# A change to a kernel

A Trainium2 kernel in Tile. Each change is traced through the code before it is run; then its result is given, and at the end why.

## The inputs

From the reference program:

~~~python
kernel_name = 'mk_adaln_d1_jaxref_r4_f4c4b8'
_drawn_inputs = setup_inputs
def setup_inputs(seed: int=0):
    np.random.seed(seed)
    _w = jnp.asarray
    def _L0_attn_setup():
        import jax, jax.numpy as jnp
        import numpy as np
        B, N, D_IN, D_OUT, H = (2, 512, 256, 256, 16)
        HEAD_DIM = D_OUT // H
        key = jax.random.key(seed)
        ks = jax.random.split(key, 8)
        s = 0.02
        return {'x': jax.random.normal(ks[0], (B, N, D_IN), dtype=jnp.float32), 'Wq': jax.random.normal(ks[1], (D_IN, D_OUT), dtype=jnp.float32) * s, 'Wk': jax.random.normal(ks[2], (D_IN, D_OUT), dtype=jnp.float32) * s, 'Wv': jax.random.normal(ks[3], (D_IN, D_OUT), dtype=jnp.float32) * s, 'Wo': jax.random.normal(ks[4], (D_OUT, D_OUT), dtype=jnp.float32) * s, 'bo': jnp.zeros((D_OUT,), dtype=jnp.float32), 'w': jax.random.uniform(ks[5], (H,), dtype=jnp.float32), 'v': jax.random.uniform(ks[6], (H,), dtype=jnp.float32)}
    _L0_attn_in = _L0_attn_setup()
    def _L0_ffn_setup():
        import jax, jax.numpy as jnp
        import numpy as np
        B, S, D = (4, 1024, 256)
        DD = 4 * D
        N_EXPERTS = 8
        CAPACITY = 1.0
        LN_EPS = 1e-05
        key = jax.random.key(seed)
        ks = jax.random.split(key, 8)
        s1 = 1.0 / np.sqrt(D)
        s2 = 1.0 / np.sqrt(DD)
        return {'x': jax.random.normal(ks[0], (B, S, D), jnp.float32), 'gate_w': jax.random.normal(ks[1], (N_EXPERTS, D), jnp.float32) * 0.02, 'ln_w': jnp.ones((D,), jnp.float32), 'ln_b': jnp.zeros((D,), jnp.float32), 'fc1s': jax.random.normal(ks[2], (N_EXPERTS, DD, D), jnp.float32) * s1, 'b1s': jax.random.normal(ks[3], (N_EXPERTS, DD), jnp.float32) * s1, 'fc2s': jax.random.normal(ks[4], (N_EXPERTS, D, DD), jnp.float32) * s2, 'b2s': jax.random.normal(ks[5], (N_EXPERTS, D), jnp.float32) * s2}
    _L0_ffn_in = _L0_ffn_setup()
    _L0_c = _w((lambda *s: np.random.randn(*s).astype(np.float32) * 0.05)(2, 256))
    _L0_wmod = _w((lambda *s: np.random.randn(*s).astype(np.float32) * 0.05)(256, 6 * 256) * 256 ** (-0.5))
    _d = {'L0_attn_x': _L0_attn_in['x'], 'L0_attn_Wq': _L0_attn_in['Wq'], 'L0_attn_Wk': _L0_attn_in['Wk'], 'L0_attn_Wv': _L0_attn_in['Wv'], 'L0_attn_Wo': _L0_attn_in['Wo'], 'L0_attn_bo': _L0_attn_in['bo'], 'L0_attn_w': _L0_attn_in['w'], 'L0_attn_v': _L0_attn_in['v'], 'L0_ffn_gate_w': _L0_ffn_in['gate_w'], 'L0_ffn_ln_w': _L0_ffn_in['ln_w'], 'L0_ffn_ln_b': _L0_ffn_in['ln_b'], 'L0_ffn_fc1s': _L0_ffn_in['fc1s'], 'L0_ffn_b1s': _L0_ffn_in['b1s'], 'L0_ffn_fc2s': _L0_ffn_in['fc2s'], 'L0_ffn_b2s': _L0_ffn_in['b2s'], 'L0_c': _L0_c, 'L0_wmod': _L0_wmod}
    _x0 = _d['L0_attn_x']
    _d['L0_attn_x'] = jax.random.normal(jax.random.fold_in(jax.random.key(seed), 1), (2, 2048, 256), dtype=_x0.dtype)
    del _x0
    return _d
def setup_inputs(seed=0):
    import zlib
    import numpy as np
    out = dict(_drawn_inputs(seed))
    spreads = {'L0_attn_bo': (0.0, 0.322), 'L0_ffn_ln_w': (1.0, 0.6), 'L0_ffn_ln_b': (0.0, 2.0)}
    factors = {'L0_attn_Wq': 8.0,
     'L0_attn_Wk': 8.0,
     'L0_attn_Wv': 8.0,
     'L0_attn_Wo': 8.0,
     'L0_attn_w': 8.0,
     'L0_attn_v': 8.0,
     'L0_ffn_b1s': 49.429,
     'L0_ffn_b2s': 64.0}
    for name, (base, spread) in spreads.items():
        noise = np.random.default_rng([zlib.crc32(name.encode()), seed]).standard_normal(out[name].shape)
        drawn = base * np.exp(spread * noise) if base else spread * noise
        out[name] = jnp.asarray(drawn.astype(out[name].dtype))
    for name, factor in factors.items():
        out[name] = (out[name] * factor).astype(out[name].dtype)
    return out
~~~

## The kernel

This version passes the check below. Parts that the changes do not touch are left out, as marked.

~~~python
from contextlib import ExitStack
import concourse.bass as bass
import concourse.tile as tile
from concourse import mybir
from concourse.bass import ds, ts
from concourse.masks import make_identity
from concourse._compat import with_exitstack
FP = mybir.dt.float32
BF = mybir.dt.bfloat16
HP = mybir.dt.float16
I32 = mybir.dt.int32
AF = mybir.ActivationFunctionType
ALU = mybir.AluOpType
AX = mybir.AxisListType
PSUM = bass.MemoryType.PSUM
DRAM = bass.MemoryType.DRAM
P = 128
B = 2
N = 2048
# ... lines 20 to 27 stand in the diff
DC = D // P
E = 8
DF = 4 * D
FC = DF // P
# ... lines 32 to 37 stand in the diff
FAR = 1024.0
def bcast_rows(row: bass.AP, n: int) -> bass.AP:
    return row.rearrange("(o d) -> o d", o=1).broadcast_to([n, row.shape[0]])
def backwards(t: bass.AP, first: int, n: int) -> bass.AP:
    return bass.AP(tensor=t.tensor, offset=t.offset + first, ap=[list(t.ap[0]), [-1, n]])
def col(v: bass.AP) -> bass.AP:
    return v.rearrange("(h o) -> h o", o=1)
@with_exitstack
def adaln_block_kernel(
    ctx: ExitStack,
    tc: tile.TileContext,
    x: bass.AP,
    wq: bass.AP,
    wk: bass.AP,
    wv: bass.AP,
    wo: bass.AP,
    bo: bass.AP,
    rw: bass.AP,
    rv: bass.AP,
    gate_wT: bass.AP,
    ln_w: bass.AP,
    ln_b: bass.AP,
    fc1T: bass.AP,
    b1T: bass.AP,
    fc2T: bass.AP,
    b2: bass.AP,
    cT: bass.AP,
    wmod: bass.AP,
    out: bass.AP,
):
    nc = tc.nc
    xr = x.rearrange("b n d -> (b n) d")
    outr = out.rearrange("b n d -> (b n) d")
    cst = ctx.enter_context(tc.tile_pool(name="cst", bufs=1))
# ... lines 72 to 81 stand in the diff
    nc.scalar.dma_start(out=lnw_sb, in_=ln_w.rearrange("(c p) -> p c", p=P))
    lnb_sb = cst.tile([P, DC], FP, name="lnb_sb")
    nc.scalar.dma_start(out=lnb_sb, in_=ln_b.rearrange("(c p) -> p c", p=P))
    modr = cst.tile([P, B, 4, D], FP, name="modr")
    modc = cst.tile([P, 2, DC, B], FP, name="modc")
    gabo = cst.tile([P, B, D], FP, name="gabo")
# ... lines 88 to 134 stand in the diff
                nc.tensor.matmul(
                    pc[:, m, :], lhsT=wm[:, k, ts(m, P)], rhs=cs[:, k, :],
                    start=(k == 0), stop=(k == DC - 1),
                )
        nc.vector.tensor_copy(modc[:, 0, :, :], pc[:, 0:DC, :])
        nc.vector.tensor_scalar(modc[:, 1, :, :], pc[:, DC : 2 * DC, :], 1.0, None, ALU.add)
        for b in range(B):
            csr = mp.tile([P, DC, P], FP, name=f"csr_{b}", tag="csr", bufs=2)
            for k in range(DC):
                nc.vector.tensor_scalar(csr[:, k, :], ones_f, cs[:, k, b : b + 1], None, ALU.mult)
            for half in range(2):
                pr = ps_m.tile([P, 512], FP, name=f"pr_{b}_{half}", tag="pr")
                for k in range(DC):
                    nc.tensor.matmul(
# ... lines 149 to 158 stand in the diff
                nc.vector.tensor_scalar(sgn, g, 0.0, 2.0, ALU.is_ge, ALU.mult)
# ... lines 160 to 384 stand in the diff
    wp = ctx.enter_context(tc.tile_pool(name="wp", bufs=2))
    fp = ctx.enter_context(tc.tile_pool(name="fp", bufs=2))
    ps_r = ctx.enter_context(tc.tile_pool(name="ps_r", bufs=2, space=PSUM))
    ps_t = ctx.enter_context(tc.tile_pool(name="ps_t", bufs=2, space=PSUM))
    ps_h = ctx.enter_context(tc.tile_pool(name="ps_h", bufs=2, space=PSUM))
    ps_o = ctx.enter_context(tc.tile_pool(name="ps_o", bufs=2, space=PSUM))
    def weights(e: int):
        w1 = wp.tile([P, DC, DF], FP, name=f"w1_{e}", tag="w1")
        nc.sync.dma_start(out=w1, in_=fc1T[e].rearrange("(c p) f -> p c f", p=P))
        w2 = wp.tile([P, FC, D], FP, name=f"w2_{e}", tag="w2")
        nc.sync.dma_start(out=w2, in_=fc2T[e].rearrange("(c p) d -> p c d", p=P))
        b2b = wp.tile([P, D], FP, name=f"b2b_{e}", tag="b2b")
        nc.sync.dma_start(out=b2b, in_=bcast_rows(b2[e], P))
        return w1, w2, b2b
    b1_sb = rt.tile([P, E * FC], FP, name="b1_sb")
    nc.sync.dma_start(out=b1_sb, in_=b1T)
    red = rt.tile([P, NT], FP, name="red")
    nc.vector.tensor_reduce(red, logits, AX.X, ALU.max)
    score = rt.tile([P, NT, E], FP, name="score")
    nc.vector.tensor_tensor(
        score, logits, red.rearrange("p (t o) -> p t o", o=1).broadcast_to([P, NT, E]), ALU.subtract
    )
    nc.scalar.activation(score, score, AF.Exp)
    nc.vector.tensor_reduce(red, score, AX.X, ALU.add)
    nc.vector.reciprocal(red, red)
    nc.vector.tensor_tensor(
        score, score, red.rearrange("p (t o) -> p t o", o=1).broadcast_to([P, NT, E]), ALU.mult
    )
    nc.sync.dma_start(
        out=z_d[:, D:ZW].rearrange("(t p) e -> p t e", p=P), in_=score
    )
    sc_e = rt.tile([P, E, NT], FP, name="sc_e")
    nc.vector.tensor_copy(sc_e, score.rearrange("p t e -> p e t"))
    thr = rt.tile([P, E], I32, name="thr0", tag="thr", bufs=2)
    nc.vector.memset(thr, 0)
    for bit in range(29, -1, -1):
        cand = small.tile([P, E], I32, name=f"cand_{bit}", tag="cand")
        nc.vector.tensor_scalar(cand, thr, 1 << bit, None, ALU.bitwise_or)
        ge = small.tile([P, E, NT], FP, name=f"ge_{bit}", tag="ge")
        nc.vector.tensor_tensor(
            ge,
            sc_e,
            cand.bitcast(FP).rearrange("p (e o) -> p e o", o=1).broadcast_to([P, E, NT]),
            ALU.is_ge,
        )
        cnt = small.tile([P, E], FP, name=f"cnt_{bit}", tag="cnt")
        nc.vector.tensor_reduce(cnt, ge, AX.X, ALU.add)
        pcnt = ps_r.tile([P, E], FP, name=f"pcnt_{bit}", tag="r")
        nc.tensor.matmul(pcnt, lhsT=ones_f, rhs=cnt, start=True, stop=True)
        inc = small.tile([P, E], I32, name=f"inc_{bit}", tag="inc")
        nc.vector.tensor_scalar(inc, pcnt, float(CAP), float(1 << bit), ALU.is_ge, ALU.mult)
        nthr = rt.tile([P, E], I32, name=f"thr_{bit}", tag="thr", bufs=2)
        nc.vector.tensor_tensor(nthr, thr, inc, ALU.bitwise_or)
        thr = nthr
    SEG = 2 * E
    strict = rt.tile([P, P], BF, name="strict")
    nc.gpsimd.memset(strict, 1.0)
    nc.gpsimd.affine_select(
        out=strict, in_=strict, pattern=[[1, P]], compare_op=ALU.is_gt, fill=0.0, base=0,
        channel_multiplier=-1,
    )
    ones_b = rt.tile([P, P], BF, name="ones_b")
    nc.vector.memset(ones_b, 1.0)
    seg = rt.tile([P, SEG, NT], FP, name="seg")
    nc.vector.memset(seg, 1.0)
    nc.vector.memset(seg[:, :, 0:1], 0.0)
    iota_s = rt.tile([P, CAP], HP, name="iota_s")
    nc.gpsimd.iota(
        iota_s, pattern=[[1, CAP]], base=0, channel_multiplier=0,
        allow_small_or_imprecise_dtypes=True,
    )
    tok = rt.tile([P, NT, 2], BF, name="tok")
    nc.gpsimd.iota(
        tok[:, :, 0], pattern=[[1, NT]], base=0, channel_multiplier=0,
        allow_small_or_imprecise_dtypes=True,
    )
    nc.gpsimd.iota(
        tok[:, :, 1], pattern=[[0, NT]], base=0, channel_multiplier=1,
        allow_small_or_imprecise_dtypes=True,
    )
    thr_b = thr.bitcast(FP).rearrange("p (e o) -> p e o", o=1).broadcast_to([P, E, NT])
    hit = rt.tile([P, 2, E, NT], BF, name="hit")
# ... lines 467 to 469 left out
    p_in = ps_r.tile([P, SEG * NT], FP, name="p_in", tag="r")
    nc.tensor.matmul(p_in, lhsT=strict, rhs=hit_f, start=True, stop=True)
    p_all = ps_r.tile([P, SEG * NT], FP, name="p_all", tag="r")
    nc.tensor.matmul(p_all, lhsT=ones_b, rhs=hit_f, start=True, stop=True)
    run = rt.tile([P, SEG, NT], FP, name="run")
    run_f = run.rearrange("p s t -> p (s t)")
    nc.vector.tensor_tensor_scan(
        run_f, seg.rearrange("p s t -> p (s t)"), p_all, 0.0, ALU.mult, ALU.add
    )
    above = rt.tile([P, E, 1], FP, name="above")
    nc.vector.tensor_copy(above, run[:, 0:E, NT - 1 : NT])
    pos = rt.tile([P, 2, E, NT], FP, name="pos")
    pos_f = pos.rearrange("p k e t -> p (k e t)")
    nc.vector.tensor_tensor(pos_f, run_f, p_all, ALU.subtract)
    nc.vector.tensor_tensor(pos_f, pos_f, p_in, ALU.add)
    nc.vector.tensor_tensor(pos[:, 1], pos[:, 1], above.broadcast_to([P, E, NT]), ALU.add)
    take = rt.tile([P, E, NT], FP, name="take")
# ... lines 487 to 489 left out
    slot = rt.tile([P, E, NT], FP, name="slot")
# ... lines 491 to 525 left out
    def expert(e: int, picked, w1, w2, b2b):
        idx, second, zs = picked
        yT = fp.tile([P, DC, CAP], FP, name=f"yT_{e}", tag="yT")
        for f in range(DC):
            tr = ps_t.tile([P, NS, P], FP, name=f"trf_{e}_{f}", tag="t")
# ... lines 531 to 536 left out
        hT = fp.tile([P, FC, CAP], FP, name=f"hT_{e}", tag="hT")
# ... lines 538 to 547 left out
        for s in range(NS):
# ... lines 549 to 552 left out
            gate = fp.tile([P, D], FP, name=f"gate_{e}_{s}", tag="gate")
# ... lines 554 to 557 left out
            po = ps_o.tile([P, D], FP, name=f"pof_{e}_{s}", tag="o")
            for f in range(FC):
                nc.tensor.matmul(
                    po, lhsT=hT[:, f, ts(s, P)], rhs=w2[:, f, :],
# ... lines 562 to 586 left out
def kernel(**inputs):
# ... lines 588 to 612 left out
    for name, a in laid.items():
        a = np.ascontiguousarray(a)
        arrays[f"in_{name}_dram"] = a
        args.append(
            nc.dram_tensor(f"in_{name}_dram", a.shape, mybir.dt.from_np(a.dtype), kind="ExternalInput").ap()
        )
    args.append(nc.dram_tensor("out_0_dram", (B, N, D), FP, kind="ExternalOutput").ap())
# ... lines 620 to 623 left out
~~~

## The check

Each version is built for the chip and then run in the instruction-level simulator with its race detector on. The run must end, and the outputs must be finite and agree with the reference within bounds. A version can fail by a data race, a semaphore race, a deadlock, NaN or inf, wrong values, a read of memory that it has not written, or a refusal by the build. The simulator fills memory that was never written with NaN and refuses most reads of bytes that still belong to an earlier tile. Tile gives a tile its slot at its first write; tiles of one tag take their slots in the order in which the code first writes them, while other ready work may be reordered; a deadlock over slots is found when the kernel is built. The race detector takes semaphore waits and drains, with what follows from them, as order. Queue order serves between TensorE's matmuls and transposes, except in the row-tile case below; on another engine it does not order a compute instruction's write after an earlier compute instruction's read, whatever the distance. It also counts as data races, when nothing orders them, two engines on one PSUM bank and 32-partition quadrant, reads included; two matmuls from different row tiles of one tiling mode into one bank and quadrant; and two Pool instructions in which different Q7 cores both read or both write the same 16 partitions, the cores being counted from each operand's start partition. A wait on an engine's compute instruction covers its earlier compute instructions. Most reads of SBUF or PSUM bytes last written under another tensor's name are refused, padding included.

## Change 1, to the kernel above

~~~diff
--- before.py
+++ after.py
@@ -20,8 +20,9 @@
 D = 256
 H = 16
 HD = D // H
-G = 4
-NG = H // G
+RG = 4
+HG = 2
+VW = HD + 1
 NQ = N // P
 NT = B * NQ
 NTOK = B * N
@@ -32,6 +33,8 @@
 CAP = NTOK // E
 NS = CAP // P
 EPS = 1e-5
+TR = 64
+TH = P // TR
 RW = N + P
 ZW = D + E
 MASKED = -3.0e38
@@ -72,10 +75,15 @@
     dram = ctx.enter_context(tc.tile_pool(name="dram", bufs=1, space=DRAM))
     rhat_d = dram.tile([H, RW], FP, name="rhat_d")
     z_d = dram.tile([NTOK, ZW], FP, name="z_d")
+    q_d = [[dram.tile([P, 512], FP, name=f"q_d_{b}_{i}") for i in range(HG * 4)] for b in range(B)]
+    k_d = [[dram.tile([P, 512], FP, name=f"k_d_{b}_{i}") for i in range(HG * 4)] for b in range(B)]
+    v_d = [[dram.tile([H, 512, VW], FP, name=f"v_d_{b}_{i}") for i in range(4)] for b in range(B)]
     ident = cst.tile([P, P], FP, name="ident")
     make_identity(nc, ident)
     ones_f = cst.tile([P, P], FP, name="ones_f")
     nc.vector.memset(ones_f, 1.0)
+    mhalf = cst.tile([P, 1], FP, name="mhalf")
+    nc.vector.memset(mhalf, -0.5)
     gw_sb = cst.tile([P, DC, E], FP, name="gw_sb")
     nc.scalar.dma_start(out=gw_sb, in_=gate_wT.rearrange("(c p) e -> p c e", p=P))
     lnw_sb = cst.tile([P, DC], FP, name="lnw_sb")
@@ -88,47 +96,69 @@
     logits = cst.tile([P, NT, E], FP, name="logits")
     actx = ctx.enter_context(ExitStack())
     aw = actx.enter_context(tc.tile_pool(name="aw", bufs=1))
-    wq_sb = aw.tile([P, DC, NG * P], FP, name="wq_sb")
-    wk_sb = aw.tile([P, DC, NG * P], FP, name="wk_sb")
-    wv_sb = aw.tile([P, DC, NG * P], FP, name="wv_sb")
-    wo_sb = aw.tile([P, B, NG, D], FP, name="wo_sb")
-    def rstd_of(dst: bass.AP, var: bass.AP):
-        nc.vector.tensor_scalar(dst, var, EPS, None, ALU.add)
-        nc.scalar.activation(dst, dst, AF.Sqrt)
-        nc.vector.reciprocal(dst, dst)
-    nc.scalar.dma_start(out=wq_sb, in_=wq.rearrange("(c p) f -> p c f", p=P))
-    nc.scalar.dma_start(out=wk_sb, in_=wk.rearrange("(c p) f -> p c f", p=P))
-    nc.scalar.dma_start(out=wv_sb, in_=wv.rearrange("(c p) f -> p c f", p=P))
-    mv1 = aw.tile([P, NT, 2], FP, name="mv1")
-    rs1 = aw.tile([P, NT], FP, name="rs1")
-    with tc.tile_pool(name="xs", bufs=3) as xs:
-        for c in range(NT // 4):
-            xt = xs.tile([P, 4, D], FP, name=f"xs_{c}", tag="xs")
-            nc.sync.dma_start(
-                out=xt, in_=xr[ds(c * 512, 512), :].rearrange("(c p) d -> p c d", p=P)
-            )
-            for k in range(4):
-                st = xs.tile([P, 6], FP, name=f"st1_{c}_{k}", tag="st")
-                nc.vector.bn_stats(st, xt[:, k, :])
-                nc.vector.bn_aggr(mv1[:, 4 * c + k, :], st)
-        rstd_of(rs1, mv1[:, :, 1])
+    wq_sb = aw.tile([P, DC, D], FP, name="wq_sb")
+    wk_sb = aw.tile([P, DC, D], FP, name="wk_sb")
+    wv_sb = aw.tile([P, DC, D], FP, name="wv_sb")
+    wo_sb = aw.tile([P, B, HG, D], FP, name="wo_sb")
+    for w, w_sb in ((wq, wq_sb), (wk, wk_sb), (wv, wv_sb)):
+        for c in range(DC):
+            nc.scalar.dma_start(
+                out=w_sb[:, c, :].rearrange("p (h f) -> p h f", f=HD),
+                in_=w[ts(c, P), :].rearrange("p (h f) -> p h f", f=32)[:, :, 0:HD],
+            )
     with tc.tile_pool(name="mod", bufs=1) as mp, tc.tile_pool(
         name="ps_m", bufs=2, space=PSUM
     ) as ps_m:
+        ct = mp.tile([P, DC, B], FP, name="ct")
+        nc.sync.dma_start(out=ct, in_=cT.rearrange("(c p) b -> p c b", p=P))
+        vw = mp.tile([P, 2], FP, name="vw")
+        for h in range(H):
+            for i, s in ((0, rv), (1, rw)):
+                nc.sync.dma_start(out=vw[ts(h, P // H), i : i + 1], in_=bcast_rows(s[h : h + 1], P // H))
         wm = mp.tile([P, DC, 6 * D], FP, name="wm")
         nc.sync.dma_start(out=wm, in_=wmod.rearrange("(c p) f -> p c f", p=P))
-        ct = mp.tile([P, DC, B], FP, name="ct")
-        nc.sync.dma_start(out=ct, in_=cT.rearrange("(c p) b -> p c b", p=P))
-        wor = mp.tile([P, NG, D], FP, name="wor")
-        nc.scalar.dma_start(out=wor, in_=wo.rearrange("(g p) f -> p g f", p=P))
+        wor = mp.tile([P, HG, D], FP, name="wor")
+        for h in range(H):
+            nc.scalar.dma_start(out=wor[ts(h % 8, HD), h // 8, :], in_=wo[ds(32 * h, HD), :])
         bob = mp.tile([P, D], FP, name="bob")
-        nc.sync.dma_start(out=bob, in_=bcast_rows(bo, P))
+        nc.scalar.dma_start(out=bob, in_=bcast_rows(bo, P))
         sg = mp.tile([P, DC, B], FP, name="sg")
         nc.scalar.activation(sg, ct, AF.Exp, scale=-1.0)
         nc.vector.tensor_scalar(sg, sg, 1.0, None, ALU.add)
         nc.vector.reciprocal(sg, sg)
         cs = mp.tile([P, DC, B], FP, name="cs")
         nc.vector.tensor_tensor(cs, ct, sg, ALU.mult)
+        RC = N * H // P
+        negw = mp.tile([P, 1], FP, name="negw")
+        nc.vector.tensor_scalar(negw, vw[:, 1:2], -1.0, None, ALU.mult)
+        ev = mp.tile([P, 1], FP, name="ev")
+        nc.scalar.activation(ev, vw[:, 0:1], AF.Exp)
+        nc.vector.tensor_scalar(ev, ev, 1.0, None, ALU.add)
+        row = mp.tile([P, 1], I32, name="row")
+        nc.gpsimd.iota(row, pattern=[[0, 1]], base=0, channel_multiplier=1)
+        nc.vector.tensor_scalar(row, row, P // H - 1, None, ALU.bitwise_and)
+        first = mp.tile([P, 1], FP, name="first")
+        nc.vector.tensor_copy(first, row)
+        nc.vector.tensor_scalar(first, first, float(RC), None, ALU.mult)
+        dist = mp.tile([P, RC], FP, name="dist")
+        nc.gpsimd.iota(
+            dist, pattern=[[1, RC]], base=0, channel_multiplier=0,
+            allow_small_or_imprecise_dtypes=True,
+        )
+        nc.vector.tensor_scalar(dist, dist, first, None, ALU.add)
+        rd = mp.tile([P, RC], FP, name="rd")
+        nc.scalar.activation(rd, dist, AF.Exp, bias=vw[:, 0:1], scale=negw)
+        nc.vector.tensor_scalar(rd, rd, 1.0, None, ALU.add)
+        nc.vector.reciprocal(rd, rd)
+        nc.vector.tensor_scalar(rd, rd, ev, 1.0 / float(HD) ** 0.5, ALU.mult, ALU.mult)
+        none = mp.tile([H, P - 1], FP, name="none")
+        nc.vector.memset(none, 0.0)
+        nc.sync.dma_start(out=rhat_d[:, 0 : P - 1], in_=none)
+        for h in range(H):
+            r = rhat_d[h, P - 1 : P - 1 + N]
+            nc.sync.dma_start(
+                out=r.rearrange("(c t) -> c t", t=RC), in_=rd[ts(h, P // H), :]
+            )
         pc = ps_m.tile([P, 2 * DC, B], FP, name="pc", tag="pc", bufs=1)
         for m in range(2 * DC):
             for k in range(DC):
@@ -149,10 +179,10 @@
                         pr, lhsT=csr[:, k, :], rhs=wm[:, k, ds(2 * D + half * 512, 512)],
                         start=(k == 0), stop=(k == DC - 1),
                     )
-                nc.vector.tensor_copy(
+                nc.scalar.copy(
                     modr[:, b, 2 * half : 2 * half + 2, :].rearrange("p s d -> p (s d)"), pr
                 )
-            nc.vector.tensor_scalar(modr[:, b, 2, :], modr[:, b, 2, :], 1.0, None, ALU.add)
+            nc.gpsimd.tensor_scalar(modr[:, b, 2, :], modr[:, b, 2, :], 1.0, None, ALU.add)
             for s in (0, 3):
                 g = modr[:, b, s, :]
                 sgn = mp.tile([P, D], FP, name=f"sgn_{b}_{s}", tag="sgn", bufs=2)
@@ -160,225 +190,410 @@
                 nc.vector.scalar_tensor_tensor(g, g, -1.0, g, ALU.mult, ALU.max)
                 nc.vector.tensor_scalar(g, g, 0.25, None, ALU.max)
                 nc.vector.scalar_tensor_tensor(g, sgn, 1.0, g, ALU.subtract, ALU.mult)
-            nc.vector.tensor_tensor(gabo[:, b, :], modr[:, b, 0, :], bob, ALU.mult)
-            for g in range(NG):
+            nc.gpsimd.tensor_tensor(gabo[:, b, :], modr[:, b, 0, :], bob, ALU.mult)
+            for g in range(HG):
                 nc.gpsimd.tensor_tensor(
                     wo_sb[:, b, g, :], wor[:, g, :], modr[:, b, 0, :], ALU.mult
                 )
-        vw = mp.tile([H, 2], FP, name="vw")
-        nc.sync.dma_start(out=vw[:, 0:1], in_=col(rv))
-        nc.sync.dma_start(out=vw[:, 1:2], in_=col(rw))
-        negw = mp.tile([H, 1], FP, name="negw")
-        nc.vector.tensor_scalar(negw, vw[:, 1:2], -1.0, None, ALU.mult)
-        ev = mp.tile([H, 1], FP, name="ev")
-        nc.scalar.activation(ev, vw[:, 0:1], AF.Exp)
-        nc.vector.tensor_scalar(ev, ev, 1.0, None, ALU.add)
-        dist = mp.tile([H, N], FP, name="dist")
-        nc.gpsimd.iota(
-            dist, pattern=[[1, N]], base=0, channel_multiplier=0,
-            allow_small_or_imprecise_dtypes=True,
-        )
-        rh = mp.tile([H, RW], FP, name="rh")
-        nc.vector.memset(rh, 0.0)
-        rd = rh[:, P - 1 : P - 1 + N]
-        nc.scalar.activation(rd, dist, AF.Exp, bias=vw[:, 0:1], scale=negw)
-        nc.vector.tensor_scalar(rd, rd, 1.0, None, ALU.add)
-        nc.vector.reciprocal(rd, rd)
-        nc.vector.tensor_scalar(
-            rd, rd, ev, 1.0 / float(HD) ** 0.5, ALU.mult, ALU.mult
-        )
-        nc.sync.dma_start(out=rhat_d, in_=rh)
     xin = actx.enter_context(tc.tile_pool(name="xin", bufs=2))
     stat = actx.enter_context(tc.tile_pool(name="stat", bufs=2))
-    hTp = actx.enter_context(tc.tile_pool(name="hTp", bufs=1))
-    qkv = actx.enter_context(tc.tile_pool(name="qkv", bufs=5))
-    tabp = actx.enter_context(tc.tile_pool(name="tabp", bufs=5))
-    sp = actx.enter_context(tc.tile_pool(name="sp", bufs=6))
-    ptp = actx.enter_context(tc.tile_pool(name="ptp", bufs=3))
-    x1p = actx.enter_context(tc.tile_pool(name="x1p", bufs=1))
+    hTp = actx.enter_context(tc.tile_pool(name="hTp", bufs=2))
+    ev_p = actx.enter_context(tc.tile_pool(name="ev_p", bufs=3))
+    krp = actx.enter_context(tc.tile_pool(name="krp", bufs=2))
+    qrp = actx.enter_context(tc.tile_pool(name="qrp", bufs=2))
+    vhp = actx.enter_context(tc.tile_pool(name="vhp", bufs=3))
+    tabp = actx.enter_context(tc.tile_pool(name="tabp", bufs=2))
+    sp = actx.enter_context(tc.tile_pool(name="sp", bufs=3))
+    PTB = 6
+    ptp = actx.enter_context(tc.tile_pool(name="ptp", bufs=PTB))
+    avp = actx.enter_context(tc.tile_pool(name="avp", bufs=2))
+    cxp = actx.enter_context(tc.tile_pool(name="cxp", bufs=1))
     ep = actx.enter_context(tc.tile_pool(name="ep", bufs=2))
-    ps_sc = actx.enter_context(tc.tile_pool(name="ps_sc", bufs=4, space=PSUM))
+    ps_sc = actx.enter_context(tc.tile_pool(name="ps_sc", bufs=1, space=PSUM))
     ps_tr = actx.enter_context(tc.tile_pool(name="ps_tr", bufs=2, space=PSUM))
-    ps_av = actx.enter_context(tc.tile_pool(name="ps_av", bufs=1, space=PSUM))
-    ps_po = actx.enter_context(tc.tile_pool(name="ps_po", bufs=1, space=PSUM))
-    def ln1_apply(b: int):
-        hT = hTp.tile([P, DC, N], FP, name=f"hT_{b}", tag="hT")
-        for c in range(NQ // 4):
-            trs = [
-                ps_tr.tile([P, 4, P], FP, name=f"tr1_{b}_{c}_{f}", tag="tr") for f in range(DC)
-            ]
+    ps_av = actx.enter_context(tc.tile_pool(name="ps_av", bufs=2, space=PSUM))
+    def rstd_of(dst: bass.AP, var: bass.AP, name: str):
+        v = stat.tile(list(dst.shape), FP, name=f"rv_{name}", tag="rv")
+        t = stat.tile(list(dst.shape), FP, name=f"rt_{name}", tag="rt")
+        r = stat.tile(list(dst.shape), FP, name=f"rr_{name}", tag="rr")
+        nc.gpsimd.tensor_scalar(v, var, EPS, None, ALU.add)
+        nc.gpsimd.tensor_tensor(r, v, mhalf.broadcast_to(list(dst.shape)), ALU.pow)
+        nc.gpsimd.tensor_tensor(t, r, r, ALU.mult)
+        nc.gpsimd.tensor_tensor(t, t, v, ALU.mult)
+        nc.gpsimd.tensor_scalar(t, t, -0.5, 1.5, ALU.mult, ALU.add)
+        nc.gpsimd.tensor_tensor(dst, r, t, ALU.mult)
+    def prologue(b: int, c: int):
+        u = f"{b}_{c}"
+        s = {}
+        def load():
+            s["x"] = xin.tile([P, 4, D], FP, name=f"xt_{u}", tag="xt")
+            nc.sync.dma_start(
+                out=s["x"], in_=xr[ds(b * N + c * 512, 512), :].rearrange("(k p) d -> p k d", p=P)
+            )
+        def stats():
+            s["mv"] = stat.tile([P, 4, 2], FP, name=f"mv1_{u}", tag="mv1")
+            s["rs"] = stat.tile([P, 4], FP, name=f"rs1_{u}", tag="rs1")
             for k in range(4):
-                t = b * NQ + 4 * c + k
-                xt = xin.tile([P, D], FP, name=f"xt_{t}", tag="xt", bufs=4)
-                nc.sync.dma_start(out=xt, in_=xr[ts(t, P), :])
+                st = stat.tile([P, 6], FP, name=f"st1_{u}_{k}", tag="st")
+                nc.vector.bn_stats(st, s["x"][:, k, :])
+                nc.vector.bn_aggr(s["mv"][:, k, :], st)
+            rstd_of(s["rs"], s["mv"][:, :, 1], f"1_{u}")
+        def apply():
+            for k in range(4):
                 nc.vector.tensor_scalar(
-                    xt, xt, mv1[:, t, 0:1], rs1[:, t : t + 1], ALU.subtract, ALU.mult
-                )
-                for f in range(DC):
-                    nc.tensor.transpose(trs[f][:, k, :], xt[:, ts(f, P)], ident)
-            for f in range(DC):
-                nc.vector.tensor_scalar(
-                    hT[:, f, ts(c, 512)],
-                    trs[f].rearrange("p c t -> p (c t)"),
-                    modc[:, 1, f, b : b + 1],
-                    modc[:, 0, f, b : b + 1],
-                    ALU.mult,
-                    ALU.add,
-                )
-        return hT
-    def project(b: int, g: int, hT):
-        qs, ks, vs = [], [], []
-        for c in range(N // 512):
-            for w_sb, tag, dst in ((wq_sb, "q", qs), (wk_sb, "k", ks)):
-                pp = ps_sc.tile([P, 512], FP, name=f"p{tag}_{b}_{g}_{c}", tag="sc")
+                    s["x"][:, k, :], s["x"][:, k, :], s["mv"][:, k, 0:1], s["rs"][:, k : k + 1],
+                    ALU.subtract, ALU.mult,
+                )
+            s["hT"] = hTp.tile([P, DC, 512], FP, name=f"hT_{u}", tag="hT")
+        def turn(f: int):
+            tr = ps_tr.tile([P, 4, P], FP, name=f"tr1_{u}_{f}", tag="tr")
+            for k in range(4):
+                nc.tensor.transpose(tr[:, k, :], s["x"][:, k, ts(f, P)], ident)
+            nc.scalar.activation(
+                s["hT"][:, f, :], tr.rearrange("p c t -> p (c t)"), AF.Identity,
+                bias=modc[:, 0, f, b : b + 1], scale=modc[:, 1, f, b : b + 1],
+            )
+        def qk(g: int, w_sb, dst, tag: str):
+            pp = ps_tr.tile([P, 512], FP, name=f"p{tag}_{u}_{g}", tag="tr")
+            for k in range(DC):
+                nc.tensor.matmul(
+                    pp, lhsT=w_sb[:, k, ts(g, P)], rhs=s["hT"][:, k, :],
+                    start=(k == 0), stop=(k == DC - 1),
+                )
+            t = ev_p.tile([P, 512], FP, name=f"{tag}_{u}_{g}", tag="qk", bufs=2)
+            nc.scalar.copy(t, pp)
+            nc.sync.dma_start(out=dst[b][g * 4 + c], in_=t)
+        def val(k2: int):
+            pv = ps_tr.tile([P, 2, D], FP, name=f"pv_{u}_{k2}", tag="tr")
+            for i in range(2):
                 for k in range(DC):
                     nc.tensor.matmul(
-                        pp, lhsT=w_sb[:, k, ts(g, P)], rhs=hT[:, k, ts(c, 512)],
+                        pv[:, i, :], lhsT=s["hT"][:, k, ts(2 * k2 + i, P)], rhs=wv_sb[:, k, :],
                         start=(k == 0), stop=(k == DC - 1),
                     )
-                t = qkv.tile([P, 512], FP, name=f"{tag}_{b}_{g}_{c}", tag=tag)
-                nc.scalar.copy(t, pp)
-                dst.append(t)
-            pv = ps_sc.tile([P, 4, P], FP, name=f"pv_{b}_{g}_{c}", tag="sc")
-            for k4 in range(4):
-                for k in range(DC):
-                    nc.tensor.matmul(
-                        pv[:, k4, :],
-                        lhsT=hT[:, k, ts(4 * c + k4, P)],
-                        rhs=wv_sb[:, k, ts(g, P)],
-                        start=(k == 0), stop=(k == DC - 1),
-                    )
-            vt = qkv.tile([P, 4, P], FP, name=f"v_{b}_{g}_{c}", tag="v")
-            nc.scalar.copy(vt, pv)
-            vs.append(vt)
-        return qs, ks, vs
-    def table(b: int, h: int):
+            vt = ev_p.tile([P, 2, H, VW], FP, name=f"vt_{u}_{k2}", tag="vt", bufs=2)
+            nc.gpsimd.memset(vt[:, :, :, HD:VW], 1.0)
+            nc.scalar.copy(vt[:, :, :, 0:HD], pv.rearrange("p k (h f) -> p k h f", f=HD))
+            for i in range(2):
+                nc.sync.dma_start(
+                    out=v_d[b][c][:, ts(2 * k2 + i, P), :].rearrange("h p f -> p h f"),
+                    in_=vt[:, i, :, :],
+                )
+        work = [load, stats, apply]
+        work += [lambda f=f: turn(f) for f in range(DC)]
+        for g in range(HG):
+            work.append(lambda g=g: qk(g, wq_sb, q_d, "q"))
+            work.append(lambda g=g: qk(g, wk_sb, k_d, "k"))
+        work += [lambda k2=k2: val(k2) for k2 in range(2)]
+        return work
+    def head_inputs(b: int, h: int):
+        g, i = h // 8, h % 8
+        kr = krp.tile([P, N], FP, name=f"kr_{b}_{h}", tag="kr")
+        qr = qrp.tile([P, N], FP, name=f"qr_{b}_{h}", tag="qr")
+        for c in range(4):
+            for r in range(RG):
+                nc.sync.dma_start(
+                    out=kr[ds(32 * r, HD), ts(c, 512)], in_=k_d[b][g * 4 + c][ts(i, HD), :]
+                )
+                nc.sync.dma_start(
+                    out=qr[ds(32 * r, HD), ts(c, 512)], in_=q_d[b][g * 4 + c][ts(i, HD), :]
+                )
         tb = tabp.tile([P, N], FP, name=f"tb_{b}_{h}", tag="tab")
-        r = rhat_d[h, :]
-        src = bass.AP(tensor=r.tensor, offset=r.offset, ap=[[1, P], [1, N]])
-        nc.sync.dma_start(out=tb, in_=src)
-        return tb
-    def attend(b: int, g: int, q: int, qs, ks, vs, tabs, x1):
-        n = (q + 1) * P
-        u = f"{b}_{g}_{q}"
-        ss = [sp.tile([P, N], FP, name=f"s_{u}_{j}", tag="s") for j in range(G)]
-        nm = stat.tile([P, G], FP, name=f"nm_{u}", tag="nm", bufs=3)
-        sm = stat.tile([P, G], FP, name=f"sm_{u}", tag="sm", bufs=3)
-        for c in range((n + 511) // 512):
-            w = min(512, n - 512 * c)
-            for j in range(G):
-                sc = ps_sc.tile([P, 512], FP, name=f"sc_{u}_{j}_{c}", tag="sc")
+        row = rhat_d[h, :]
+        nc.sync.dma_start(
+            out=tb, in_=bass.AP(tensor=row.tensor, offset=row.offset, ap=[[1, P], [1, N]])
+        )
+        vh = vhp.tile([P, NQ * VW + 16], FP, name=f"vh_{b}_{h}", tag="vh")
+        nc.gpsimd.memset(vh[:, NQ * VW :], 0.0)
+        for c in range(4):
+            nc.sync.dma_start(
+                out=vh[:, ds(4 * c * VW, 4 * VW)].rearrange("p (k f) -> p k f", f=VW),
+                in_=v_d[b][c][h].rearrange("(k p) f -> p k f", p=P),
+            )
+        return kr, qr, tb, vh
+    def epilogue(b: int, g: int, cx, last: bool):
+        u = f"{b}_{g}"
+        s = {}
+        _, sb, cb1, gb = (modr[:, b, i, :] for i in range(4))
+        tt = nc.vector.tensor_tensor if last else nc.gpsimd.tensor_tensor
+        def load():
+            s["x1"] = ep.tile([P, 4, D], FP, name=f"x1_{u}", tag="x1")
+            nc.sync.dma_start(
+                out=s["x1"], in_=xr[ds(b * N + g * 512, 512), :].rearrange("(k p) d -> p k d", p=P)
+            )
+            for k in range(4):
+                nc.gpsimd.tensor_tensor(s["x1"][:, k, :], s["x1"][:, k, :], gabo[:, b, :], ALU.add)
+            s["mv2"] = stat.tile([P, 4, 2], FP, name=f"mv2_{u}", tag="mv2")
+            s["mv3"] = stat.tile([P, 4, 2], FP, name=f"mv3_{u}", tag="mv3")
+            s["rs2"] = stat.tile([P, 4], FP, name=f"rs2_{u}", tag="rs2")
+            s["rs3"] = stat.tile([P, 4], FP, name=f"rs3_{u}", tag="rs3")
+            s["h2"] = ep.tile([P, 4, D], FP, name=f"h2_{u}", tag="h2", bufs=1)
+        def turn(k: int):
+            tr = ps_tr.tile([P, HG, P], FP, name=f"trc_{u}_{k}", tag="tr")
+            for f in range(HG):
+                nc.tensor.transpose(tr[:, f, :], cx[:, 4 * g + k, ts(f, P)], ident)
+            s["cT"] = ep.tile([P, HG, P], FP, name=f"cT_{u}_{k}", tag="cT")
+            nc.scalar.copy(s["cT"], tr)
+        def project(k: int):
+            po = ps_tr.tile([P, D], FP, name=f"po_{u}_{k}", tag="tr")
+            for f in range(HG):
                 nc.tensor.matmul(
-                    sc[:, :w],
-                    lhsT=qs[q // 4][32 * j : 32 * j + HD, ts(q % 4, P)],
-                    rhs=ks[c][32 * j : 32 * j + HD, :w],
-                    start=True, stop=True,
-                )
-                nc.vector.scalar_tensor_tensor(
-                    ss[j][:, ds(512 * c, w)], sc[:, :w], 0.0,
-                    backwards(tabs[j], n - 1 - 512 * c, w), ALU.max, ALU.mult,
-                )
-        for j in range(G):
-            s = ss[j]
-            nc.vector.tensor_reduce(nm[:, j : j + 1], s[:, :n], AX.X, ALU.max, negate=True)
-            nc.gpsimd.affine_select(
-                out=s[:, ts(q, P)], in_=s[:, ts(q, P)], pattern=[[-1, P]],
-                compare_op=ALU.is_ge, fill=MASKED, base=0, channel_multiplier=1,
-            )
-            nc.scalar.activation(
-                s[:, :n], s[:, :n], AF.Exp, bias=nm[:, j : j + 1], accum_out=sm[:, j : j + 1]
-            )
-        av = ps_av.tile([P, P], FP, name=f"av_{u}", tag="av")
-        for j in range(G):
-            for k0 in range(0, q + 1, 4):
-                kn = min(4, q + 1 - k0)
-                tr = ps_tr.tile([P, 4, P], FP, name=f"tr_{u}_{j}_{k0}", tag="tr")
-                for k in range(kn):
-                    nc.tensor.transpose(tr[:, k, :], ss[j][:, ts(k0 + k, P)], ident)
-                pt = ptp.tile([P, 4, P], FP, name=f"pt_{u}_{j}_{k0}", tag="pt")
-                nc.scalar.copy(pt[:, :kn, :], tr[:, :kn, :])
-                for k in range(kn):
-                    nc.tensor.matmul(
-                        av[ts(j, 32), :],
-                        lhsT=vs[k0 // 4][:, k, ts(j, 32)],
-                        rhs=pt[:, k, :],
-                        start=(k0 + k == 0), stop=(k0 + k == q),
-                    )
-        rc = stat.tile([P, G], FP, name=f"rc_{u}", tag="rc", bufs=3)
-        nc.vector.reciprocal(rc, sm)
-        rx = ep.tile([P, G, 32], FP, name=f"rx_{u}", tag="rx")
-        nc.gpsimd.tensor_copy(
-            rx, rc.rearrange("p (j o) -> p j o", o=1).broadcast_to([P, G, 32])
-        )
-        trr = ps_tr.tile([P, 4, P], FP, name=f"trr_{u}", tag="tr")
-        nc.tensor.transpose(trr[:, 0, :], rx.rearrange("p j o -> p (j o)"), ident)
-        rT = ep.tile([P, P], FP, name=f"rT_{u}", tag="rT")
-        nc.scalar.copy(rT, trr[:, 0, :])
-        cT_sb = ep.tile([P, P], FP, name=f"cT_{u}", tag="cTu")
-        nc.vector.tensor_tensor(cT_sb, av, rT, ALU.mult)
-        po = ps_po.tile([P, D], FP, name=f"po_{u}", tag="po")
-        nc.tensor.matmul(po, lhsT=cT_sb, rhs=wo_sb[:, b, g, :], start=True, stop=True)
-        nc.vector.tensor_tensor(x1[:, q, :], po, x1[:, q, :], ALU.add)
-    def epilogue(b: int, x1, mv):
-        _, sb, cb1, gb = (modr[:, b, s, :] for s in range(4))
-        rs = stat.tile([P, NQ], FP, name=f"rs2_{b}", tag="rs2")
-        rstd_of(rs, mv[:, :, 1])
-        halves = [
-            sp.tile([P, NQ // 2, D], FP, name=f"h2_{b}_{i}", tag="s") for i in range(2)
-        ]
-        h2s = [halves[t // (NQ // 2)][:, t % (NQ // 2), :] for t in range(NQ)]
-        mv3 = stat.tile([P, NQ, 2], FP, name=f"mv3_{b}", tag="mv3")
-        pg = ps_av.tile([P, NQ, E], FP, name=f"pg_{b}", tag="av")
-        for t in range(NQ):
-            h2 = h2s[t]
+                    po, lhsT=s["cT"][:, f, :], rhs=wo_sb[:, b, f, :],
+                    start=(f == 0), stop=(f == HG - 1),
+                )
+            x1 = s["x1"][:, k, :]
+            nc.vector.tensor_tensor(x1, po, x1, ALU.add)
+            st = stat.tile([P, 6], FP, name=f"st2_{u}_{k}", tag="st")
+            nc.vector.bn_stats(st, x1)
+            nc.vector.bn_aggr(s["mv2"][:, k, :], st)
+            if k == 3:
+                rstd_of(s["rs2"], s["mv2"][:, :, 1], f"2_{u}")
+        def modulate(k: int):
+            x1, h2 = s["x1"][:, k, :], s["h2"][:, k, :]
             nc.vector.tensor_scalar(
-                h2, x1[:, t, :], mv[:, t, 0:1], rs[:, t : t + 1], ALU.subtract, ALU.mult
-            )
-            nc.vector.tensor_tensor(h2, h2, cb1, ALU.mult)
-            nc.vector.tensor_tensor(h2, h2, sb, ALU.add)
-            base = ep.tile([P, D], FP, name=f"base_{b}_{t}", tag="row", bufs=4)
+                h2, x1, s["mv2"][:, k, 0:1], s["rs2"][:, k : k + 1], ALU.subtract, ALU.mult
+            )
+            tt(h2, h2, cb1, ALU.mult)
+            tt(h2, h2, sb, ALU.add)
+            base = ep.tile([P, D], FP, name=f"base_{u}_{k}", tag="row", bufs=3)
             nc.gpsimd.tensor_tensor(base, h2, gb, ALU.mult)
-            nc.gpsimd.tensor_tensor(base, base, x1[:, t, :], ALU.add)
-            nc.sync.dma_start(out=outr[ds(b * N + t * P, P), :], in_=base)
-            st = stat.tile([P, 6], FP, name=f"st3_{b}_{t}", tag="st")
+            nc.gpsimd.tensor_tensor(base, base, x1, ALU.add)
+            nc.sync.dma_start(out=outr[ds(b * N + (4 * g + k) * P, P), :], in_=base)
+        def score(k: int):
+            h2 = s["h2"][:, k, :]
+            st = stat.tile([P, 6], FP, name=f"st3_{u}_{k}", tag="st")
             nc.vector.bn_stats(st, h2)
-            nc.vector.bn_aggr(mv3[:, t, :], st)
-            tr = ps_tr.tile([P, 4, P], FP, name=f"trg_{b}_{t}", tag="tr")
+            nc.vector.bn_aggr(s["mv3"][:, k, :], st)
+            tr = ps_tr.tile([P, DC, P], FP, name=f"trg_{u}_{k}", tag="tr")
             for f in range(DC):
                 nc.tensor.transpose(tr[:, f, :], h2[:, ts(f, P)], ident)
-            hT2 = ep.tile([P, DC, P], FP, name=f"hT2_{b}_{t}", tag="hT2")
-            nc.scalar.copy(hT2, tr[:, :DC, :])
+            s["hT2"] = ep.tile([P, DC, P], FP, name=f"hT2_{u}_{k}", tag="cT")
+            nc.scalar.copy(s["hT2"], tr)
+        def gate(k: int):
+            pg = ps_tr.tile([P, E], FP, name=f"pg_{u}_{k}", tag="tr")
             for f in range(DC):
                 nc.tensor.matmul(
-                    pg[:, t, :], lhsT=hT2[:, f, :], rhs=gw_sb[:, f, :],
+                    pg, lhsT=s["hT2"][:, f, :], rhs=gw_sb[:, f, :],
                     start=(f == 0), stop=(f == DC - 1),
                 )
-        nc.vector.tensor_copy(logits[:, ts(b, NQ), :], pg)
-        rs3 = stat.tile([P, NQ], FP, name=f"rs3_{b}", tag="rs3")
-        rstd_of(rs3, mv3[:, :, 1])
-        for t in range(NQ):
-            z = ep.tile([P, D], FP, name=f"z_{b}_{t}", tag="row", bufs=4)
+            nc.scalar.copy(logits[:, b * NQ + 4 * g + k, :], pg)
+            if k == 3:
+                rstd_of(s["rs3"], s["mv3"][:, :, 1], f"3_{u}")
+        def rows(k: int):
+            z = ep.tile([P, D], FP, name=f"z_{u}_{k}", tag="row", bufs=3)
             nc.vector.tensor_scalar(
-                z, h2s[t], mv3[:, t, 0:1], rs3[:, t : t + 1], ALU.subtract, ALU.mult
-            )
-            nc.sync.dma_start(out=z_d[ds(b * N + t * P, P), 0:D], in_=z)
-    for b in range(B):
-        hT = ln1_apply(b)
-        x1 = x1p.tile([P, NQ, D], FP, name=f"x1_{b}", tag="x1")
-        nc.sync.dma_start(out=x1, in_=x[b].rearrange("(t p) d -> p t d", p=P))
-        for t in range(NQ):
-            nc.gpsimd.tensor_tensor(x1[:, t, :], x1[:, t, :], gabo[:, b, :], ALU.add)
-        mv = stat.tile([P, NQ, 2], FP, name=f"mv2_{b}", tag="mv2")
-        for g in range(NG):
-            qs, ks, vs = project(b, g, hT)
-            tabs = [table(b, G * g + j) for j in range(G)]
-            for q in range(NQ):
-                attend(b, g, q, qs, ks, vs, tabs, x1)
-                if g == NG - 1:
-                    st = stat.tile([P, 6], FP, name=f"st2_{b}_{q}", tag="st")
-                    nc.vector.bn_stats(st, x1[:, q, :])
-                    nc.vector.bn_aggr(mv[:, q, :], st)
-        epilogue(b, x1, mv)
+                z, s["h2"][:, k, :], s["mv3"][:, k, 0:1], s["rs3"][:, k : k + 1],
+                ALU.subtract, ALU.mult,
+            )
+            nc.sync.dma_start(out=z_d[ds(b * N + (4 * g + k) * P, P), 0:D], in_=z)
+        work = [load]
+        for k in range(4):
+            work += [lambda k=k: turn(k), lambda k=k: project(k)]
+        work += [lambda k=k: modulate(k) for k in range(4)]
+        for k in range(4):
+            work += [lambda k=k: score(k), lambda k=k: gate(k)]
+        work += [lambda k=k: rows(k) for k in range(4)]
+        return work
+    PACKS = [[0, 1, 2, 3], [4, 5], [6, 7]] + [[q] for q in range(8, NQ)]
+    units = [(b, h, qs) for b in range(B) for h in range(H) for qs in PACKS]
+    TB = 4 * TH
+    inputs = {}
+    ctxs = {}
+    groups = {}
+    sums = {}
+    queues = [[] for _ in range(RG)]
+    order = []
+    live = []
+    rounds = []
+    closing = []
+    fillers = []
+    def scores(i: int):
+        b, h, qs = units[i]
+        kr, qr, tb, _ = inputs[b, h]
+        sc = ps_sc.tile([P, RG, 512], FP, name=f"sc_{i}", tag="sc")
+        s = sp.tile([P, N], FP, name=f"s_{i}", tag="s")
+        m = stat.tile([P, 4], FP, name=f"m_{i}", tag="m", bufs=3)
+        at, spans = 0, []
+        for q in qs:
+            w = P * (q + 1) // RG
+            for r in range(RG):
+                nc.tensor.matmul(
+                    sc[:, r, ds(at, w)],
+                    lhsT=qr[ds(32 * r, HD), ts(q, P)],
+                    rhs=kr[ds(32 * r, HD), ts(r, w)],
+                    start=True, stop=True,
+                )
+            spans.append((q, at, w))
+            at += w
+        for j, (q, at, w) in enumerate(spans):
+            n = RG * w
+            rev = bass.AP(
+                tensor=tb.tensor, offset=tb.offset + n - 1, ap=[list(tb.ap[0]), [-w, RG], [-1, w]]
+            )
+            nc.vector.tensor_tensor_reduce(
+                out=s[:, ds(RG * at, n)].rearrange("p (r w) -> p r w", w=w),
+                in0=sc[:, :, ds(at, w)], in1=rev, scale=1.0, scalar=0.0,
+                op0=ALU.mult, op1=ALU.max, accum_out=m[:, j : j + 1],
+            )
+        for j, (q, at, w) in enumerate(spans):
+            n = RG * w
+            nc.vector.tensor_scalar(
+                s[:, ds(RG * at, n)], s[:, ds(RG * at, n)], 0.0, m[:, j : j + 1],
+                ALU.max, ALU.subtract,
+            )
+            diag = s[:, ds(RG * at + n - P, P)]
+            nc.gpsimd.affine_select(
+                out=diag, in_=diag, pattern=[[-1, P]],
+                compare_op=ALU.is_ge, fill=MASKED, base=0, channel_multiplier=1,
+            )
+        blocks = [(q, kt) for q in qs for kt in range(q + 1)]
+        pt = {}
+        for k0 in range(0, len(blocks), TB):
+            rounds.append((i, s, pt, blocks, k0, min(TB, len(blocks) - k0)))
+    def turn_round():
+        i, s, pt, blocks, k0, kn = rounds.pop(0)
+        b, h, qs = units[i]
+        if k0 == 0:
+            while len(live) >= PTB - 1:
+                products(4)
+            pt["t"] = ptp.tile([P, 16, P], FP, name=f"pt_{i}", tag="pt")
+            pt["left"] = len(blocks)
+            live.append(pt)
+        trs = [
+            ps_tr.tile([P, TB, TR], FP, name=f"tr_{i}_{k0}_{a}", tag="tr") for a in range(TH)
+        ]
+        for k in range(kn):
+            for a in range(TH):
+                nc.tensor.transpose(
+                    trs[a][:, k, :], s[ts(a, TR), ts(k0 + k, P)], ident[ts(a, TR), ts(a, TR)]
+                )
+        for a in range(TH):
+            nc.scalar.activation(
+                pt["t"][:, ds(k0, kn), ts(a, TR)], trs[a][:, :kn, :], AF.Exp
+            )
+        for k in range(k0, k0 + kn):
+            q, kt = blocks[k]
+            g = q // 4
+            if (b, h, g) not in groups:
+                groups[b, h, g] = dict(left=sum(4 * g + j + 1 for j in range(4)), id=(b, h, g))
+                order.append(groups[b, h, g])
+            j = q % 4 if h % 2 == 0 else 3 - q % 4
+            queues[j].append((groups[b, h, g], q, kt, pt, k))
+    def products(n: int, full: bool = False):
+        done = 0
+        while done < n:
+            ok = [j for j in range(RG) if queues[j] and queues[j][0][0] in order[:2]]
+            if not ok or (full and len(ok) < RG):
+                break
+            for j in ok:
+                grp, q, kt, pt, k = queues[j].pop(0)
+                b, h, g = grp["id"]
+                if "av" not in grp:
+                    grp["av"] = ps_av.tile([P, P], FP, name=f"av_{b}_{h}_{g}", tag="av")
+                vh = inputs[b, h][3]
+                nc.tensor.matmul(
+                    grp["av"][ds(32 * j, 32), :],
+                    lhsT=vh[:, ds(kt * VW, 32)], rhs=pt["t"][:, k, :],
+                    start=(kt == 0), stop=(kt == q),
+                )
+                done += 1
+                pt["left"] -= 1
+                if pt["left"] == 0:
+                    live.remove(pt)
+                grp["left"] -= 1
+                if grp["left"] == 0:
+                    order.remove(grp)
+                    grp["sb"] = avp.tile([P, P], FP, name=f"avs_{b}_{h}_{g}", tag="avs")
+                    nc.scalar.copy(grp["sb"], grp["av"])
+                    closing.append([grp, 0])
+        return done
+    def close_groups():
+        for c in list(closing):
+            grp, stage = c
+            b, h, g = grp["id"]
+            u = f"{b}_{h}_{g}"
+            if stage == 0:
+                tr = ps_tr.tile([P, RG, 32], FP, name=f"trs_{u}", tag="tr")
+                nc.tensor.transpose(tr.rearrange("p j f -> p (j f)"), grp["sb"], ident)
+                if (b, h) not in sums:
+                    sums[b, h] = [avp.tile([P, NQ, VW], FP, name=f"cs_{b}_{h}", tag="cs"), 0]
+                nc.scalar.copy(sums[b, h][0][:, ts(g, 4), :], tr[:, :, 0:VW])
+                sums[b, h][1] += 1
+            else:
+                closing.remove(c)
+                if sums[b, h][1] < 4 and h < H - 1:
+                    continue
+                if h == 0:
+                    ctxs[b] = cxp.tile([P, NQ, D], FP, name=f"ctx_{b}", tag="ctx")
+                gs = [g] if h == H - 1 else range(4)
+                cs = sums[b, h][0]
+                if h < H - 1:
+                    if sums[b, h][1] > 4:
+                        continue
+                    sums[b, h][1] = 5
+                rc = avp.tile([P, NQ], FP, name=f"rc_{u}", tag="rc")
+                g0, gn = gs[0], len(gs)
+                nc.vector.reciprocal(
+                    rc[:, 0 : 4 * gn].rearrange("p (q o) -> p q o", o=1),
+                    cs[:, ds(4 * g0, 4 * gn), HD:VW],
+                )
+                o = ctxs[b][:, ds(4 * g0, 4 * gn), ts(h, HD)].rearrange("p (g j) f -> p g j f", j=4)
+                if h % 2:
+                    o = bass.AP(
+                        tensor=o.tensor, offset=o.offset + 3 * D,
+                        ap=[list(o.ap[0]), list(o.ap[1]), [-D, 4], list(o.ap[3])],
+                    )
+                nc.vector.tensor_tensor(
+                    o, cs[:, ds(4 * g0, 4 * gn), 0:HD].rearrange("p (g j) f -> p g j f", j=4),
+                    rc[:, 0 : 4 * gn].rearrange("p (g j o) -> p g j o", j=4, o=1)
+                    .broadcast_to([P, gn, 4, HD]),
+                    ALU.mult,
+                )
+                if h == H - 1:
+                    fillers.extend(epilogue(b, g, ctxs[b], b == B - 1))
+                continue
+            c[1] += 1
+    ENG = mybir.EngineType
+    with tc.manual_schedule(engines={ENG.PE, ENG.DVE, ENG.Activation, ENG.Pool}):
+        ahead = [prologue(0, c) for c in range(4)]
+        for w in ahead[0][:1] + ahead[1][:1]:
+            w()
+        for c in range(4):
+            if c + 2 < 4:
+                pass
+            for w in ahead[c][1 if c < 2 else 0 :]:
+                w()
+        for c in range(4):
+            fillers.extend(prologue(1, c))
+        inputs[0, 0] = head_inputs(0, 0)
+        inputs[0, 1] = head_inputs(0, 1)
+        i = 0
+        while i < len(units) or rounds or any(queues) or closing or fillers:
+            held = len(rounds)
+            if i < len(units):
+                b, h, qs = units[i]
+                scores(i)
+                nb = sum(q + 1 for q in qs)
+                if qs == [4, 5]:
+                    nh = b * H + h + 1
+                    if 1 < nh < B * H:
+                        inputs[divmod(nh, H)] = head_inputs(*divmod(nh, H))
+            else:
+                nb = 16
+            close_groups()
+            new = len(rounds) - held
+            n_old = held // 2 if i < len(units) else held
+            n_now = held - (len([r for r in rounds[:held] if r[0] == i - 1]) // 2) if i < len(units) else held
+            first = min(1, n_now)
+            for k in range(n_now):
+                turn_round()
+                products(-(-nb // max(1, n_now)), full=i < len(units))
+            if n_now == 0:
+                products(nb, full=i < len(units))
+            for _ in range(1 if i < len(units) else 4):
+                if fillers:
+                    fillers.pop(0)()
+            i += 1
     actx.close()
     rt = ctx.enter_context(tc.tile_pool(name="rt", bufs=1))
     small = ctx.enter_context(tc.tile_pool(name="small", bufs=2))
~~~

### Trace

1. Hunks, in order.
- Constants: `NG`/`G` go; `RG=4`, `HG=2`, `VW=17`, `TR=64`, `TH=2` come.
- DRAM tiles `q_d`, `k_d`, `v_d`; constant `mhalf`.
- Weights packed to 256 columns; LN1 statistics move into `prologue`.
- Decay table rebuilt as [128, 256] and stored per head to `rhat_d`; some `modr`/`gabo` work moves to ACT and Pool.
- New pools: `ps_sc` 1 (four banks), `ps_tr` 2, `ps_av` 2, `ptp` 6, `sp` 3, `cxp` 1, others.
- `scores`, `turn_round`, `products`, `close_groups`, `epilogue`, and `fillers` popped under `tc.manual_schedule` on PE, DVE, ACT and Pool.

2. Weights. The old load filled 512 columns with heads at `32 * j`, so `f=32` and `0:HD` take the 16 real columns of each head. `wor[ts(h % 8, HD), h // 8, :]` puts head h at feature 16h, where `ctxs` puts it with `ts(h, HD)`. This closes.

3. Table. `RC` = 2048·16/128 = 256 and partition 8h+c holds distances 256c to 256c+255, since `row` is p & 7 and `first` is that times 256. DRAM columns 0..126 come from `none`, 127..2174 from `rd`; column 2175 is never written. Is it read? `tb` reads p+m, at most 127+2047 = 2174. For query block q, `rev` gives index n-1-key, hence 127 plus distance. Correct, and nothing unwritten is read.

4. Score layout and banks. Unit 0 has widths 32, 64, 96, 128 (320 in all); [6,7] has 224+256 = 480; q=15 has 512. Each row tile r writes `sc[:, r, ...]`, which is its own 2 KiB bank, so the PSUM page's row-tile collision is avoided. In `s` the span begins at 4·`at`, which matches block index k0+k in the transposes. Block counts are 10, 11, 15 and at most 16, the size of `pt`. ReLU after a nonnegative table equals ReLU before it; the maximum starts at 0, as before.

5. Transposes. Two row tiles of 64 write two separate `tr` tiles, each 8·64·4 = 2 KiB. A later round reuses a bank only after ACT has read it. PSUM total is 4+2+2 = 8 banks.

6. AV products. Output quadrant 32j gets one q of a group, with `start=(kt == 0)`. By the Trainium skill's PSUM page the clear covers the bank times the written quadrant, so another quadrant's open sum survives. For kt=15, `vh` columns 255..286 are read of 288; 272..287 come from the memset and the rest from the DMAs. The surplus rows are finite and dropped by `tr[:, :, 0:VW]`.

7. Odd heads. j = 3 - q%4 is undone by offset `3 * D` and step `-D`. The writes land at the right q.

8. SBUF in bytes, attention phase: cst 12480, aw 10240, xin 8192, stat 736, hTp 8192, ev_p 4096+4352, krp 16384, qrp 16384, vhp 3456, tabp 16384, sp 24576, ptp 49152, avp 3328, cxp 16384, ep 8192+4096+2048+3072 = 17408. The sum is 211744, under about 208 KiB. It fits, narrowly.

9. Slots of `s`. At iteration i, `n_now` is `held` less half the rounds of unit i-1, so all of i-2 is transposed by the end of iteration i. Live at `scores(i+1)` are i-1, i, i+1: three, equal to `sp`. For `pt`, `while len(live) >= PTB - 1` leaves at most five live. Every queue is FIFO and groups enter `order` ascending, so the loop always makes progress. `ps_av` is limited to two groups by `order[:2]`. `vh` of head h+1 needs h-2 finished; a lag of five units cannot reach back past the 11 units of head h-1.

10. Batch 1 inputs. A prologue has 3+2+4+2 = 11 fillers, four make 44, one per unit, done by about unit 44. `head_inputs(1, 0)` comes at unit 166. The DRAM tiles are written before then.

11. `cxp`, one slot of tag `ctx`. The allocation is `ctxs[b] = cxp.tile([P, NQ, D], ..., tag="ctx")` at `h == 0`, and the first write is the DVE multiply just after it. Who still reads `ctx_0` then? The reader is `nc.tensor.transpose(tr[:, f, :], cx[:, 4 * g + k, ts(f, P)], ident)`, inside the epilogue fillers.
- Each head has 3+8 = 11 units. Head 15 of batch 0 is units 165..175.
- Its group 0 closes a few units after 165, so `fillers.extend(epilogue(0, 0, ...))` happens near 168. Groups 1 to 3 follow, the last near 178.
- One epilogue is 1+8+4+8+4 = 25 fillers; four make 100.
- `range(1 if i < len(units) else 4)` pops one per unit while units remain (352 units).
- Head 0 of batch 1 is units 176..186; its fourth group reaches stage 1 near 188 to 192. By then 20 to 25 fillers have been popped, all of group 0.
- `turn(0)` of group 1 is about filler 27, near unit 194; `turn(3)` of group 3 is about filler 83, near unit 250.

12. Can the write of `ctx_1` go ahead of those reads? The slot is freed only after every accessor of `ctx_0`, which includes the transposes near unit 250. With `bufs=1` there is no other slot. DVE and PE are both in the `manual_schedule` engine set, whose name and the code's interleaving indicate that they keep written order. DVE therefore stops at the `ctx_1` multiply. Can PE still reach the later transposes? After the multiply, `scores(i+1)` may fill `sc`, but its `tensor_tensor_reduce` is behind the blocked DVE write. `scores(i+2)` needs the single `sc` slot, which that reduce releases. PE stops there, roughly 60 units before the last read of `ctx_0`. The cycle is: DVE `ctx_1` write, release of `ctx_0`, PE `turn` of `epilogue(0, 3)`, PE `scores(i+2)`, DVE reduce of unit i+1, DVE `ctx_1` write.

13. Does a lag in the products save it? `live` holds at most five units, so head 0's last group closes by about unit 193, still 50 or more before the last read. Even with reordering left free, the `s` and `inputs` slots limit how far PE runs ahead, though that case is less sure.

14. Other places. The `rstd_of` step r·(1.5 - 0.5·v·r²) is right; for `ALU.pow` on Pool the Trainium skill does not say. Pool touches no PSUM: its operands are `modr`, `wor`, `x1`, `vt`, `s`. In the epilogue, `h2` with one slot is safe because fillers run in sequence. MASKED is finite through the transpose, and its exponential is 0.

15. Weighing. Layouts, banks, table and space close. The one fault found is the single `ctx` slot, wanted by batch 1 while about 75 queued fillers of batch 0, with their reads of `ctx_0`, are not yet issued. It holds on every schedule that keeps the written order, and would be met when slots are assigned in the build. The remaining doubt is a refusal of `pow` on Pool, or a builder that treats the order more loosely. The forecast is a deadlock.

Verdict before the run: it deadlocks (chance of passing: 12 in 100).

### Result

The version deadlocked.

~~~text
DeadlockException: Deadlock detected!
Tile x1_0_3_18502 (needed by I-18503, InstDMACopy from kernel.py::321) is waiting for a slot of tag 'x1' of pool 'ep' (bufs=2); all of that tag's slots are held by x1_0_1_14714, x1_0_2_16663.
Tile kr_1_3_14840 (needed by I-14842, InstDMACopy from kernel.py::295) is waiting for a slot of tag 'kr' of pool 'krp' (bufs=2); all of that tag's slots are held by kr_1_1_13182, kr_1_2_14020.
Tile qr_1_3_14841 (needed by I-14843, InstDMACopy from kernel.py::298) is waiting for a slot of tag 'qr' of pool 'qrp' (bufs=2); all of that tag's slots are held by qr_1_1_13183, qr_1_2_14021.
Tile tb_1_3_14874 (needed by I-14875, InstDMACopy from kernel.py::303) is waiting for a slot of tag 'tab' of pool 'tabp' (bufs=2); all of that tag's slots are held by tb_1_1_13216, tb_1_2_14054.
Tile ctx_1_14469 (needed by I-14472, InstTensorTensor from kernel.py::546) is waiting for a slot of tag 'ctx' of pool 'cxp' (bufs=1); all of that tag's slots are held by ctx_0_2035.
Tile sc_196_14588 (needed by I-14591, InstMatmult from kernel.py::420) is waiting for a slot of tag 'sc' of pool 'ps_sc' (bufs=1); all of that tag's slots are held by sc_195_14521.
If the tiles on a line above must be live at the same time, raise bufs= for their tag or give some of them another tag.
  line 835, in kernel: with tile.TileContext(nc) as tc:
~~~

## Trying a fix

Steps 11 and 12 found this: `ctx_1_14469` waits for the one `ctx` slot behind `ctx_0_2035`, while `sc_196_14588` waits behind `sc_195_14521`, stopping PE before the later `turn` fillers. Batch 0's queued epilogues must be issued before that write; a second 16384-byte slot would exceed step 8's space.

~~~diff
--- before.py
+++ after.py
@@ -525,4 +525,6 @@
                     continue
                 if h == 0:
+                    while b and fillers:
+                        fillers.pop(0)()
                     ctxs[b] = cxp.tile([P, NQ, D], FP, name=f"ctx_{b}", tag="ctx")
                 gs = [g] if h == H - 1 else range(4)
~~~

Batch 1's head 0 cannot finish a group before batch 0's last group, since each product queue is FIFO. All four epilogues are therefore queued when the drain starts, and every read of `ctx_0` precedes the new write on PE. No space is added. About 75 fillers run together, but each that uses a `tr` tile allocates and consumes it in order. A later fault, such as `pow` on Pool or a race hidden behind the build failure, remains possible. Chance of passing: 73 in 100.

The patched version passed the check.

The pass confirms that issuing batch 0's queued fillers before `ctx_1` is first written cures the fault; the patched version was not run on a chip. The patch gives up interleaving those fillers one per unit with batch 1's scores. In "precedes the new write on PE", only the reads are PE's: the write is the DVE multiply. "Batch 0's queued epilogues must be issued" asks too much: only the `turn` fillers read `ctx_0`, the last of them is filler 83 of 100, and the drain goes on past it. A second `ctx` slot paid for by `PTB = 4` also balances in bytes, but is untested.

## Why change 1 failed

By the build message and the code, a tag's slot returns only when its tile's accessors are done, and engines under `manual_schedule` keep written order. A deferred reader must therefore be written before the first write that needs its slot, unless its engine can reach it without waiting on that write or on work held up behind it. Before the change there was no `ctx` tile, and `epilogue(b, x1, mv)` issued all of a batch's deferred reads at the end of its own pass through the loop, ahead of the next batch.

On a chip. The build stops while the instructions are being ordered, so no program exists and nothing reaches a chip.

The trace in hindsight. The forecast was right. Steps 11 and 12 decided it; the stop at `scores(i+2)` has i = 194.

Step 11 places its events a few units too early:
- "near 168" and "the last near 178": group 1's load is the 26th filler and is popped in unit 196 or later, so group 0's fillers start in unit 171 or later. Head 0's last group reaches stage 1 eight units after its last scores, and the same lag puts head 15's last group near 183.
- "near 188 to 192": `I-14472` lies just before `sc_195_14521`, so the write falls in unit 194.
- "near unit 194" for `turn(0)` of group 1: its load tile `x1_0_1_14714` comes after `sc_196_14588`, so that turn is issued later than unit 196's scores.

None of these slips changes the cycle.

Step 14's list of Pool operands is incomplete: Pool also works on `bob`, `gabo`, `h2`, `base`, `vh` and the `rstd_of` tiles, among others. These are all in SBUF, so its conclusion holds.

Step 12 inferred what `manual_schedule` does; the reported cycle supports written order. The doubt over `ALU.pow` on Pool in steps 14 and 15 played no part: the patched version keeps that step and passed.

To carry over. When work on an earlier tile is deferred into a queue drained one item per step, and its engines keep written order, count the steps until the last deferred read and compare with the first write that needs that tile's slot. If the write comes first and the readers' engine must wait on that write or on work held up behind it, either drain the deferred readers before that write, or give the tag another slot and find its bytes.
